# A change to a kernel

A Trainium2 kernel in Tile. Each change is traced through the code before it is run; then its result is given, and at the end why.

## The inputs

The reference program's inputs, by name, type and shape:

~~~text
L0_attn_x: float32 [16, 512, 128]
L0_attn_Wq: float32 [128, 128]
L0_attn_Wk: float32 [128, 32]
L0_attn_Wv: float32 [128, 32]
L0_attn_Wo: float32 [128, 128]
L0_ffn_Win: float32 [128, 64]
L0_ffn_bin_: float32 [64]
L0_ffn_W1: float32 [64, 16]
L0_ffn_b1: float32 [64, 16]
L0_ffn_W2: float32 [64, 16]
L0_ffn_b2: float32 [64]
L0_ffn_Wout: float32 [64, 128]
L0_ffn_bout: float32 [128]
L1_attn_W_toP: float32 [128, 64]
L1_attn_W_U: float32 [128, 64, 4]
L1_attn_W_F: float32 [128, 64]
L1_attn_W_V: float32 [64, 4]
L1_attn_W_lam: float32 [64, 64]
L1_attn_B_mat: float32 [64, 64]
L1_attn_C_mat: float32 [64, 64]
L1_attn_W_fromP: float32 [64, 128]
L1_ffn_gate_w: float32 [8, 128]
L1_ffn_w1: float32 [8, 128, 512]
L1_ffn_w2: float32 [8, 512, 128]
~~~

## The kernel

This version passes the check below.

~~~python
from contextlib import ExitStack
import concourse.bass as bass
import concourse.tile as tile
from concourse import mybir
from concourse.masks import make_causal_mask, make_identity
from concourse._compat import with_exitstack
F32 = mybir.dt.float32
U32 = mybir.dt.uint32
BF16 = mybir.dt.bfloat16
AF = mybir.ActivationFunctionType
ALU = mybir.AluOpType
AX = mybir.AxisListType
P = 128
S = 512
NT = S // P
D = 128
M = 64
HALF = 8
HD = 8
NR = 4
NG = 4
NH = NR * NG
NQP = 10
NKP = 3
MXR = 96
E = 8
F = 512
NF = F // P
CAP = 128
GB = 8
AHEAD = 5
EPS = 1e-5
NEG = -1.0e30
@with_exitstack
def tile_macaron(
    ctx: ExitStack,
    tc: tile.TileContext,
    x_in, wq_in, wk_in, wv_in, wo_in,
    win_in, bin_in, kw1_in, kb1_in, kw2_in, kb2_in, wout_in, bout_in,
    wtop_in, wu_in, wf_in, wvv_in, wlam_in, bmat_in, cmat_in, wfrom_in,
    gate_in, mw1_in, mw2_in,
    rope_in, rows_in,
    out,
):
    nc = tc.nc
    B = x_in.shape[0]
    PSUM = bass.MemoryType.PSUM
    const = ctx.enter_context(tc.tile_pool(name="const", bufs=1))
    x = []
    for b in range(B):
        xt = const.tile([P, NT, D], F32, name=f"x{b}")
        x.append(xt)
    def load(b):
        nc.sync.dma_start(out=x[b], in_=x_in[b].rearrange("(c p) d -> p c d", p=P))
    load(0)
    xnd = [tc.dram_tile([S, D], F32, name=f"xnd{b}") for b in range(B)]
    ident = const.tile([P, P], F32, name="ident")
    make_identity(nc, ident)
    mhalf = const.tile([P, NT], F32, name="mhalf")
    nc.gpsimd.memset(mhalf, -0.5)
    gate_sb = const.tile([E, D], F32, name="gate_sb")
    nc.scalar.dma_start(out=gate_sb, in_=gate_in)
    gateT = const.tile([D, E], F32, name="gateT")
    NG2 = B // GB
    scores = [const.tile([P, NT, GB, E], F32, name=f"scores{g}") for g in range(NG2)]
    tokT = [const.tile([CAP, GB * E], F32, name=f"tokT{g}") for g in range(NG2)]
    tokI = [const.tile([CAP, GB * E], U32, name=f"tokI{g}") for g in range(NG2)]
    gainT = [const.tile([CAP, GB * E], F32, name=f"gainT{g}") for g in range(NG2)]
    with ExitStack() as ph:
        cst = ph.enter_context(tc.tile_pool(name="p1_const", bufs=1))
        small = ph.enter_context(tc.tile_pool(name="p1_small", bufs=4))
        w2p = ph.enter_context(tc.tile_pool(name="p1_w2", bufs=2))
        w1p = ph.enter_context(tc.tile_pool(name="p1_w1", bufs=1))
        vap = ph.enter_context(tc.tile_pool(name="p1_va", bufs=3))
        hp = ph.enter_context(tc.tile_pool(name="p1_h", bufs=5))
        ptp = ph.enter_context(tc.tile_pool(name="p1_pt", bufs=2))
        mm = ph.enter_context(tc.tile_pool(name="p1_mm", bufs=2, space=PSUM))
        avp = ph.enter_context(tc.tile_pool(name="p1_av", bufs=1, space=PSUM))
        kap = ph.enter_context(tc.tile_pool(name="p1_ka", bufs=1, space=PSUM))
        scp = ph.enter_context(tc.tile_pool(name="p1_sc", bufs=2, space=PSUM))
        stp = ph.enter_context(tc.tile_pool(name="p1_st", bufs=2, space=PSUM))
        qkp = ph.enter_context(tc.tile_pool(name="qk", bufs=1))
        rtp = ph.enter_context(tc.tile_pool(name="rt", bufs=1))
        win = cst.tile([D, 2, M], F32, name="win")
        binc = cst.tile([P, 1], F32, name="binc")
        kw1 = cst.tile([P, HALF], F32, name="kw1")
        kb1 = cst.tile([P, HALF], F32, name="kb1")
        kw2 = cst.tile([P, HALF], F32, name="kw2")
        for a in range(2):
            rows = slice(a * M, (a + 1) * M)
            cols = slice(a * HALF, (a + 1) * HALF)
            nc.scalar.dma_start(out=win[:, a, :], in_=win_in)
            nc.scalar.dma_start(out=binc[rows, :], in_=bin_in.unsqueeze(1))
            nc.scalar.dma_start(out=kw1[rows, :], in_=kw1_in[:, cols])
            nc.scalar.dma_start(out=kb1[rows, :], in_=kb1_in[:, cols])
            nc.scalar.dma_start(out=kw2[rows, :], in_=kw2_in[:, cols])
        kb2 = cst.tile([M, 1], F32, name="kb2")
        nc.scalar.dma_start(out=kb2, in_=kb2_in.unsqueeze(1))
        wout = cst.tile([P, D], F32, name="wout")
        for a in range(2):
            nc.scalar.dma_start(out=wout[a * M : (a + 1) * M, :], in_=wout_in)
        bout = cst.tile([1, D], F32, name="bout")
        nc.scalar.dma_start(out=bout, in_=bout_in.unsqueeze(0))
        rbias = cst.tile([P, HALF], F32, name="rbias")
        w2w = cst.tile([P, HALF, D], F32, name="w2w")
        ones = cst.tile([1, P], F32, name="ones1")
        onec = cst.tile([P, 1], F32, name="onec")
        kcr = cst.tile([1, D], F32, name="kcr")
        kcst = cst.tile([P, D], F32, name="kcst")
        KR = NR * HD
        wq = cst.tile([D, NH, HD], F32, name="wq")
        nc.sync.dma_start(out=wq, in_=wq_in.rearrange("k (h d) -> k h d", d=HD))
        wk = cst.tile([D, 2, NR, HD], F32, name="wk")
        nc.sync.dma_start(out=wk[:, 0, :, :], in_=wk_in.rearrange("k (h d) -> k h d", d=HD))
        wv = cst.tile([D, KR], F32, name="wv")
        nc.sync.dma_start(out=wv, in_=wv_in)
        wo = cst.tile([D, D], F32, name="wo")
        nc.sync.dma_start(out=wo, in_=wo_in)
        rope = cst.tile([P, 2, S], F32, name="rope")
        nc.sync.dma_start(out=rope, in_=rope_in)
        for b in range(1, B):
            load(b)
        hh = HD // 2
        wqr = cst.tile([D, NH, HD], F32, name="wqr")
        identb = cst.tile([P, P], BF16, name="identb")
        causal = cst.tile([P, P], BF16, name="causal")
        QP = [qkp.tile([P, NG, S], BF16, name=f"qp{i}", tag=f"qp{i}") for i in range(NQP)]
        KP = [qkp.tile([P, NR, S], BF16, name=f"kp{i}", tag=f"kp{i}") for i in range(NKP)]
        ROWS = slice(0, MXR + 3)
        def packed(b):
            return [QP[(NR * b + r) % NQP] for r in range(NR)], KP[b % NKP]
        wlam = cst.tile([P, P], F32, name="wlam")
        nc.gpsimd.memset(wlam, 0.0)
        for a in range(2):
            rows = slice(a * M, (a + 1) * M)
            nc.sync.dma_start(out=wlam[rows, rows], in_=wlam_in)
        wf = cst.tile([D, M], F32, name="wf")
        nc.sync.dma_start(out=wf, in_=wf_in)
        lbias = cst.tile([P, 1], F32, name="lbias")
        wb = cst.tile([D, M], F32, name="wb")
        wx = cst.tile([D, D], F32, name="wx")
        wc = cst.tile([P, D], F32, name="wc")
        ph.enter_context(tc.manual_schedule(engines={
            mybir.EngineType.PE, mybir.EngineType.Activation, mybir.EngineType.DVE, mybir.EngineType.Pool}))
        def step(g):
            return g is not None and next(g, g) is not g
        def run(g):
            while step(g):
                pass
        held, kan_held = [0], [0]
        def bank(shape, dtype, name):
            while held[0] == 2:
                yield
            held[0] += 1
            return mm.tile(shape, dtype, name=name, tag="mm")
        def freed():
            held[0] -= 1
        def together(*gs):
            got, live = [None] * len(gs), list(enumerate(gs))
            while live:
                left = []
                for i, g in live:
                    try:
                        next(g)
                        left.append((i, g))
                    except StopIteration as end:
                        got[i] = end.value
                live = left
                if live:
                    yield
            return got
        def norm(xt, name="kan_xT", pool=None):
            st = small.tile([P, NT, 6], F32, name="ln_st")
            mv = small.tile([P, NT, 2], F32, name="ln_mv")
            for c in range(NT):
                nc.vector.bn_stats(out=st[:, c, :], in_=xt[:, c, :])
            yield
            for c in range(NT):
                nc.vector.bn_aggr(out=mv[:, c, :], in_=st[:, c, :])
            rstd = small.tile([P, NT], F32, name="ln_rstd")
            nc.vector.tensor_scalar_add(rstd, mv[:, :, 1], EPS)
            nc.gpsimd.tensor_tensor(rstd, rstd, mhalf, ALU.pow)
            yield
            yield
            xl = w2p.tile([P, NT, D], F32, name="kan_x")
            for c in range(NT):
                nc.vector.tensor_scalar(xl[:, c, :], xt[:, c, :], mv[:, c, 0:1], rstd[:, c : c + 1],
                                        ALU.subtract, ALU.mult)
            yield
            yield
            xT = yield from turned(xl, name, pool or w2p)
            return xl, xT
        def turned(src, name, pool):
            ps = yield from bank([P, NT, P], F32, "ps_t")
            for c in range(NT):
                nc.tensor.transpose(ps[:, c, :], src[:, c, :], ident)
            yield
            dst = pool.tile([P, S], F32, name=name)
            nc.scalar.copy(dst, ps.rearrange("p c q -> p (c q)"))
            freed()
            yield
            return dst
        def kan(b):
            _, xT = yield from norm(x[b])
            nc.gpsimd.tensor_tensor(x[b], x[b], kcst.unsqueeze(1).to_broadcast([P, NT, D]), ALU.add)
            ps = yield from bank([P, S], F32, "ps_s")
            nc.tensor.matmul(ps, lhsT=win.rearrange("d a m -> d (a m)"), rhs=xT, start=True, stop=True)
            yield
            sk = w2p.tile([P, S], F32, name="kan_s")
            nc.scalar.copy(sk, ps)
            freed()
            yield
            while kan_held[0]:
                yield
            kan_held[0] = 1
            po = kap.tile([P, NT, D], F32, name="ps_ko")
            hs = []
            for t in range(HALF + 1):
                if t < HALF:
                    h = hp.tile([P, S], F32, name="kan_h")
                    nc.scalar.activation(h, sk, AF.Relu, bias=rbias[:, t : t + 1], scale=kw1[:, t : t + 1])
                    hs.append(h)
                if t > 0:
                    u = t - 1
                    for c in range(NT):
                        nc.tensor.matmul(po[:, c, :], lhsT=hs[u][:, bass.ts(c, P)], rhs=w2w[:, u, :],
                                         start=(u == 0 and c == 0), stop=(u == HALF - 1), skip_group_check=True)
                yield
                yield
            nc.vector.tensor_add(x[b], po, x[b])
            kan_held[0] = 0
            yield
        def parts(r, dst, copies):
            copies(dst[:, 0, :], r)
            yield
            nc.gpsimd.tensor_tensor(r, r, dst[:, 0, :], ALU.subtract)
            yield
            copies(dst[:, 1, :], r)
            yield
            nc.gpsimd.tensor_tensor(dst[:, 2, :], r, dst[:, 1, :], ALU.subtract)
            yield
        def spread(part, heads, name):
            scr = tc.dram_tile([3, HD, heads, S], BF16, name=name)
            for i in range(3):
                nc.sync.dma_start(out=scr[i].rearrange("d h t -> h d t"), in_=part[:, i, :])
            return scr
        def attn_in(b, st):
            _, xT = yield from norm(x[b])
            pk = yield from bank([2 * KR, S], F32, "ps_pk")
            nc.tensor.matmul(pk, lhsT=wk.rearrange("k w h d -> k (w h d)"), rhs=xT, start=True, stop=True)
            yield
            ka = w1p.tile([KR, S], F32, name="rope_ka")
            nc.vector.tensor_mul(ka, pk[0:KR, :], rope[0:KR, 0, :])
            kb = w1p.tile([KR, S], F32, name="rope_kb")
            nc.vector.tensor_mul(kb, pk[KR : 2 * KR, :], rope[KR : 2 * KR, 1, :])
            freed()
            pa = yield from bank([P, S], F32, "ps_pa")
            nc.tensor.matmul(pa, lhsT=wq.rearrange("k h d -> k (h d)"), rhs=xT, start=True, stop=True)
            yield
            nc.gpsimd.tensor_tensor(ka, ka, kb, ALU.add)
            ta = w1p.tile([P, S], F32, name="rope_a")
            nc.vector.tensor_mul(ta, pa, rope[:, 0, :])
            freed()
            pb = yield from bank([P, S], F32, "ps_pb")
            nc.tensor.matmul(pb, lhsT=wqr.rearrange("k h d -> k (h d)"), rhs=xT, start=True, stop=True)
            yield
            tb = w1p.tile([P, S], F32, name="rope_b")
            nc.vector.tensor_mul(tb, pb, rope[:, 1, :])
            freed()
            pv = yield from bank([P, NT, KR], F32, "ps_v")
            for c in range(NT):
                nc.tensor.matmul(pv[:, c, :], lhsT=xT[:, bass.ts(c, P)], rhs=wv, start=True, stop=True)
            yield
            nc.gpsimd.tensor_tensor(ta, ta, tb, ALU.add)
            kpart = w1p.tile([KR, 3, S], BF16, name="kpart")
            kp_steps = parts(ka, kpart, nc.gpsimd.tensor_copy)
            step(kp_steps)
            va = vap.tile([P, NT, NR, 32], F32, name="va")
            nc.gpsimd.memset(va[:, :, :, HD:32], 0.0)
            nc.gpsimd.memset(va[:, :, :, HD : HD + 1], 1.0)
            nc.vector.tensor_copy(va[:, :, :, 0:HD], pv.rearrange("p c (r d) -> p c r d", d=HD))
            freed()
            st["va"] = va
            yield
            qpart = w1p.tile([P, 3, S], BF16, name="qpart")
            qp_steps = parts(ta, qpart, nc.scalar.copy)
            while step(qp_steps):
                step(kp_steps)
                yield
            run(kp_steps)
            qp, kp = packed(b)
            ks = spread(kpart, NR, f"ks{b}")
            qs = spread(qpart, NH, f"qs{b}")
            N = 3 * HD
            for j in range(3):
                nc.sync.dma_start(
                    out=kp[j * N : (j + 1) * N, :, :],
                    in_=ks[j].rearrange("d r t -> d (r t)").unsqueeze(0).to_broadcast([3, HD, NR * S]),
                )
            for r in range(NR):
                while taken[0] < NR * b + r - NQP + 1:
                    yield
                src = qs[:, :, r * NG : (r + 1) * NG, :].rearrange("i d h t -> (i d) (h t)")
                nc.sync.dma_start(out=qp[r][0 : 3 * N, :, :],
                                  in_=src.unsqueeze(0).to_broadcast([3, N, NG * S]))
            yield
        def prepare():
            nc.vector.scalar_tensor_tensor(rbias, in0=kw1, scalar=binc, in1=kb1, op0=ALU.mult, op1=ALU.add)
            nc.gpsimd.memset(ones, 1.0)
            nc.gpsimd.memset(onec, 1.0)
            psc = yield from bank([1, D], F32, "ps_kc")
            nc.tensor.matmul(psc, lhsT=kb2, rhs=wout[0:M, :], start=True, stop=True)
            nc.vector.tensor_add(kcr, psc, bout)
            freed()
            yield
            psc = yield from bank([P, D], F32, "ps_kc2")
            nc.tensor.matmul(psc, lhsT=ones, rhs=kcr, start=True, stop=True)
            nc.vector.tensor_scalar_mul(kcst, psc, 0.5)
            freed()
            for u in range(HALF):
                nc.vector.tensor_scalar(w2w[:, u, :], wout, kw2[:, u : u + 1], 0.5, ALU.mult, ALU.mult)
                if u == HALF // 2:
                    yield
            yield
            nc.vector.tensor_copy(wqr[:, :, 0:hh], wq[:, :, hh:HD])
            nc.vector.tensor_copy(wqr[:, :, hh:HD], wq[:, :, 0:hh])
            nc.vector.tensor_copy(wk[:, 1, :, 0:hh], wk[:, 0, :, hh:HD])
            nc.vector.tensor_copy(wk[:, 1, :, hh:HD], wk[:, 0, :, 0:hh])
            make_identity(nc, identb)
            make_causal_mask(nc, causal, NEG)
            yield
            for i in range(NQP):
                nc.gpsimd.memset(QP[i][MXR - 32 : MXR, :, :], 0.0)
                if i < NKP:
                    nc.vector.memset(KP[i][MXR - 32 : MXR, :, :], 0.0)
                    nc.vector.memset(KP[i][MXR : MXR + 3, :, :], 1.0)
                yield
            psg = yield from bank([D, E], F32, "ps_gate")
            nc.tensor.transpose(psg, gate_sb, ident[0:E, 0:E])
            nc.vector.tensor_copy(gateT, psg)
            freed()
            yield
        def stage_in(b, st):
            yield from kan(b)
            yield from attn_in(b, st)
        BANKS = [(3, (0,)), (3, (1,)), (3, (2,)), (3, (3,)), (2, (0,)), (2, (1,)), (2, (2,)), (2, (3,)),
                 (1, (0, 1)), (1, (2, 3)), (0, (0, 1, 2, 3))]
        def in_bank(ps, gs):
            return ps.rearrange("p (u w) -> p u w", w=S // len(gs))
        def maxima(b, st):
            qp, kp = packed(b)
            for half in range(2):
                mneg = w2p.tile([P, NT, NH // 2], F32, name="mneg")
                for r in (2 * half, 2 * half + 1):
                    for c, gs in BANKS:
                        n = (c + 1) * P
                        v = in_bank(scp.tile([P, S], F32, name="ps_sc"), gs)
                        nc.tensor.matmul(v[:, :, n - P : n], lhsT=identb,
                                         rhs=causal.unsqueeze(1).to_broadcast([P, len(gs), P]),
                                         start=True, stop=False, skip_group_check=True)
                        for u, g in enumerate(gs):
                            nc.tensor.matmul(v[:, u, 0:n], lhsT=qp[r][0 : 9 * HD, g, bass.ts(c, P)],
                                             rhs=kp[0 : 9 * HD, r, 0:n],
                                             start=False, stop=(u == len(gs) - 1), skip_group_check=True)
                        h = (r % 2) * NG + gs[0]
                        nc.vector.tensor_reduce(mneg[:, c, h : h + len(gs)], v[:, :, 0:n], AX.X, ALU.max, negate=True)
                        yield
                sides.append(max_rows(b, half, mneg))
        def max_rows(b, half, mneg):
            H2 = NH // 2
            ms = w2p.tile([P, NT, 3, H2], BF16, name="ms")
            r = w2p.tile([P, NT, H2], F32, name="ms_r")
            nc.vector.tensor_copy(ms[:, :, 0, :], mneg)
            nc.vector.tensor_sub(r, mneg, ms[:, :, 0, :])
            nc.vector.tensor_copy(ms[:, :, 1, :], r)
            nc.vector.tensor_sub(ms[:, :, 2, :], r, ms[:, :, 1, :])
            yield
            yield
            pm = yield from bank([3 * H2, NT, P], BF16, "ps_m")
            for c in range(NT):
                nc.tensor.transpose(pm[:, c, :], ms[:, c, :, :].rearrange("p i h -> p (i h)"), identb)
            yield
            mr = w2p.tile([3 * H2, S], BF16, name="mr")
            nc.vector.tensor_copy(mr, pm.rearrange("p c q -> p (c q)"))
            freed()
            scr = tc.dram_tile([3, H2, S], BF16, name=f"ms{b}_{half}")
            nc.sync.dma_start(out=scr.rearrange("i h t -> (i h) t"), in_=mr)
            for k in range(2):
                nc.sync.dma_start(out=packed(b)[0][2 * half + k][MXR : MXR + 3, :, :],
                                  in_=scr[:, k * NG : (k + 1) * NG, :])
            yield
        OFF = [0, 512, 896, 1152]
        def weights(b, st):
            qp, kp = packed(b)
            st["pt"] = {}
            for r in range(NR):
                pt = ptp.tile([P, NG, 1280], F32, name="pt")
                st["pt"][r] = pt
                for c, gs in BANKS:
                    c = NT - 1 - c
                    n = S - c * P
                    v = in_bank(stp.tile([P, S], F32, name="ps_st"), gs)
                    for u, g in enumerate(gs):
                        nc.tensor.matmul(v[:, u, 0:n], lhsT=kp[ROWS, r, bass.ts(c, P)],
                                         rhs=qp[r][ROWS, g, c * P : S], start=True, stop=True)
                    o = pt[:, gs[0] : gs[0] + len(gs), OFF[c] : OFF[c] + n]
                    nc.scalar.activation(o, v[:, :, 0:n], AF.Exp, scale=HD ** -0.5)
                    dg = o[:, :, 0:P]
                    nc.gpsimd.affine_select(out=dg, in_=dg, compare_op=ALU.is_ge, fill=0.0, base=0,
                                            pattern=[[0, len(gs)], [1, P]], channel_multiplier=-1)
                    if c == NT - 1:
                        taken[0] = NR * b + r + 1
                    yield
        def outputs(b, st, r):
            pt, va, y = st["pt"].pop(r), st["va"], st["y"]
            yield
            yield
            po = avp.tile([P, S], F32, name="ps_av")
            for c in range(NT):
                n = S - c * P
                for g in range(NG):
                    nc.tensor.matmul(po[32 * g : 32 * g + 32, c * P : S], lhsT=va[:, c, r, :],
                                     rhs=pt[:, g, OFF[c] : OFF[c] + n], start=(c == 0), stop=(c == NT - 1))
                yield
            oT = w2p.tile([P, NT, P], F32, name="oT")
            nc.scalar.copy(oT.rearrange("p c q -> p (c q)"), po)
            yield
            pq = yield from bank([P, NT, NG, 32], F32, "ps_oq")
            for c in range(NT):
                nc.tensor.transpose(pq[:, c, :, :].rearrange("p r w -> p (r w)"), oT[:, c, :], ident)
            yield
            rd = small.tile([P, NT, NG, 1], F32, name="rden")
            nc.vector.reciprocal(rd, pq[:, :, :, HD : HD + 1])
            nc.vector.tensor_mul(y[:, :, r, :, :], pq[:, :, :, 0:HD], rd.to_broadcast([P, NT, NG, HD]))
            freed()
            st["out"].append(r)
            yield
        def stage_out(b, st):
            yT = yield from turned(st["y"].rearrange("p c r g d -> p c (r g d)"), "yT", w1p)
            po = yield from bank([P, NT, D], F32, "ps_o")
            for c in range(NT):
                nc.tensor.matmul(po[:, c, :], lhsT=yT[:, bass.ts(c, P)], rhs=wo, start=True, stop=True)
            yield
            nc.vector.tensor_add(x[b], po, x[b])
            freed()
            yield
            yield from kan(b)
            yield from gated(0, b)
        scored = [0, 0]
        routed = set()
        done = [0]
        hurry = [False]
        def gated(k, b):
            xn, xT = yield from norm(x[b])
            nc.sync.dma_start(out=xnd[b].rearrange("(c p) d -> p c d", p=P), in_=xn)
            ps = yield from bank([P, NT, E], F32, "ps_g")
            for c in range(NT):
                nc.tensor.matmul(ps[:, c, :], lhsT=xT[:, bass.ts(c, P)], rhs=gateT, start=True, stop=True)
            yield
            nc.vector.tensor_copy(scores[b // GB][:, :, b % GB, :], ps)
            freed()
            scored[k] += 1
            yield
        def routing(k, g):
            while scored[k] < (g + 1) * GB:
                yield
            N = GB * E
            sc3 = scores[g].rearrange("p c b e -> p (c b) e")
            mx = rtp.tile([P, NT * GB], F32, name="mx")
            probs = rtp.tile([P, NT, N], F32, name="probs")
            pr3 = probs.rearrange("p c (b e) -> p (c b) e", e=E)
            wide = [P, NT * GB, E]
            nc.vector.tensor_reduce(mx, sc3, AX.X, ALU.max)
            nc.vector.tensor_sub(pr3, sc3, mx.unsqueeze(2).to_broadcast(wide))
            yield
            nc.scalar.activation(pr3, pr3, AF.Exp)
            yield
            yield
            sm = rtp.tile([P, NT * GB], F32, name="sm")
            nc.vector.tensor_reduce(sm, pr3, AX.X, ALU.add)
            nc.vector.reciprocal(sm, sm)
            nc.vector.tensor_mul(pr3, pr3, sm.unsqueeze(2).to_broadcast(wide))
            yield
            yield
            ps = yield from bank([N, NT, P], F32, "ps_p")
            for c in range(NT):
                nc.tensor.transpose(ps[:, c, :], probs[:, c, :], ident)
            yield
            wk = rtp.tile([N, S], F32, name="wk")
            nc.vector.tensor_copy(wk, ps.rearrange("n c q -> n (c q)"))
            freed()
            gain = rtp.tile([N, CAP], F32, name="gain")
            tok = rtp.tile([N, CAP], U32, name="tok")
            for i in range(CAP // 8):
                m8 = gain[:, bass.ts(i, 8)]
                for op in range(3):
                    if op == 0:
                        nc.vector.max(out=m8, in_=wk)
                    elif op == 1:
                        nc.vector.max_index(tok[:, bass.ts(i, 8)], m8, wk)
                    else:
                        nc.vector.match_replace(out=wk, in_to_replace=m8, in_values=wk, imm_value=-1.0)
                    yield
                    if not hurry[0]:
                        yield
                        yield
                        yield
            tokf = rtp.tile([N, CAP], F32, name="tokf")
            nc.vector.tensor_copy(tokf, tok)
            yield
            ps = yield from bank([P, 2, N], F32, "ps_r")
            nc.tensor.transpose(ps[:, 0, :], tokf, ident[0:N, 0:N])
            nc.tensor.transpose(ps[:, 1, :], gain, ident[0:N, 0:N])
            yield
            nc.vector.tensor_copy(tokI[g], ps[:, 0, :])
            nc.vector.tensor_copy(tokT[g], ps[:, 0, :])
            nc.vector.tensor_scalar_mul(gainT[g], ps[:, 1, :], 0.5)
            freed()
            routed.add((k, g))
            yield
        final = [(NR * (B - 1) + r) % NQP for r in range(NR)]
        mw1, mw2, xgs, xins = [], [], [], []
        def expert_weights():
            homes = [f"qp{i}" for i in range(NQP) if i not in final]
            homes += [f"kp{i}" for i in range(NKP) if i != (B - 1) % NKP]
            for e in range(0, E, 2):
                w1 = qkp.tile([D, 2, F], F32, name=f"mw1_{e}", tag=homes[e])
                w2 = qkp.tile([P, 2, NF, D], F32, name=f"mw2_{e}", tag=homes[e + 1])
                for i in range(2):
                    nc.sync.dma_start(out=w1[:, i, :], in_=mw1_in[e + i])
                    nc.sync.dma_start(out=w2[:, i, :, :], in_=mw2_in[e + i].rearrange("(c p) d -> p c d", p=P))
                    mw1.append(w1[:, i, :])
                    mw2.append(w2[:, i, :, :])
        order = [(k, b, e) for k in range(2) for b in range(B) for e in range(E)]
        begun, fetched, moved = [0], [0], [0]
        def fetch():
            for i, (k, b, e) in enumerate(order):
                g, n = b // GB, (b % GB) * E + e
                while (k, g) not in routed or i >= moved[0] + 2 * E or taken[0] < NR * (B - 1) + min(i // E, 1) + 1:
                    yield
                if i in (0, E):
                    xgs.append(qkp.tile([CAP, E, D], F32, name=f"xg{i}", tag=f"qp{final[i // E]}"))
                nc.gpsimd.indirect_dma_start(
                    out=xgs[i // E % 2][:, e, :], out_offset=None, in_=xnd[b],
                    in_offset=bass.IndirectOffsetOnAxis(ap=tokI[g][:, n : n + 1], axis=0),
                )
                fetched[0] += 1
                yield
        def dispatch():
            while taken[0] < NR * B:
                yield
            for i, (k, b, e) in enumerate(order):
                while i >= fetched[0] or i > begun[0] + AHEAD:
                    yield
                if i in (0, E):
                    xins.append(qkp.tile([D, E, CAP], F32, name=f"xin{i}", tag=f"qp{final[2 + i // E]}"))
                ps = yield from bank([D, CAP], F32, "ps_x")
                nc.tensor.transpose(ps, xgs[i // E % 2][:, e, :], ident)
                yield
                copy = nc.vector.tensor_copy if e % 2 else nc.scalar.copy
                copy(xins[i // E % 2][:, e, :], ps)
                freed()
                moved[0] += 1
        def experts():
            mo = ptp.tile([P, 10, S], F32, name="mo", tag="pt")
            hs = [mo[:, i, :].rearrange("p (f j) -> p f j", f=NF) for i in range(4)]
            sels = [mo[:, 4 + i, :] for i in range(4)]
            yes = [mo[:, 8, bass.ts(i, D)] for i in range(4)]
            iota = mo[:, 9, :]
            nc.gpsimd.iota(iota, pattern=[[1, S]], base=0, channel_multiplier=0,
                           allow_small_or_imprecise_dtypes=True)
            line, acc = [None, None, None], None
            sides.append(dispatch())
            while begun[0] < len(order) or any(line):
                now = None
                if begun[0] < moved[0]:
                    i = begun[0]
                    now = order[i] + (i % 4,)
                    k, b, e, u = now
                    begun[0] += 1
                    pst = scp.tile([P, NF, CAP], F32, name="ps_h", tag="ps_sc")
                    for f in range(NF):
                        nc.tensor.matmul(pst[:, f, :], lhsT=mw1[e][:, bass.ts(f, P)],
                                         rhs=xins[i // E % 2][:, e, :], start=True, stop=True)
                    nc.scalar.activation(hs[u], pst, AF.Gelu)
                yield
                if line[1]:
                    k, b, e, u = line[1]
                    g, n = b // GB, (b % GB) * E + e
                    nc.vector.tensor_scalar(sels[u], iota, tokT[g][:, n : n + 1], None, ALU.is_equal)
                    py = stp.tile([CAP, D], F32, name="ps_y", tag="ps_st")
                    for f in range(NF):
                        nc.tensor.matmul(py, lhsT=hs[u][:, f, :], rhs=mw2[e][:, f, :],
                                         start=(f == 0), stop=(f == NF - 1))
                    nc.scalar.activation(yes[u], py, AF.Copy, scale=gainT[g][:, n : n + 1])
                yield
                if line[2]:
                    k, b, e, u = line[2]
                    if e == 0:
                        acc = avp.tile([P, NT, D], F32, name="acc", tag="ps_av")
                    for c in range(NT):
                        nc.tensor.matmul(acc[:, c, :], lhsT=sels[u][:, bass.ts(c, P)], rhs=yes[u],
                                         start=(e == 0 and c == 0), stop=(e == E - 1),
                                         skip_group_check=True)
                    if e == E - 1:
                        nc.vector.tensor_add(x[b], acc, x[b])
                        if k == 0:
                            done[0] += 1
                        else:
                            nc.sync.dma_start(out=out[b].rearrange("(c p) d -> p c d", p=P), in_=x[b])
                yield
                line = [now] + line[:2]
        def folded():
            tmp = w2p.tile([P, 2, M, 4], F32, name="wu", tag="kan_s")
            wu, wvb = tmp[:, 0, :, :], tmp[:, 1, :, :]
            nc.sync.dma_start(out=wu, in_=wu_in)
            nc.sync.dma_start(out=wvb.rearrange("p m a -> p (m a)"),
                              in_=wvv_in.rearrange("m a -> (m a)").partition_broadcast(P))
            tm2 = w2p.tile([P, S], F32, name="wtmp", tag="oT")
            weff, bmat, cmat, cT = (tm2[:, bass.ts(i, M)] for i in range(4))
            wfrom, weffT = tm2[:, 2 * P : 3 * P], tm2[:, 3 * P : 4 * P]
            nc.sync.dma_start(out=weff, in_=wtop_in)
            nc.sync.dma_start(out=bmat[0:M, :], in_=bmat_in)
            nc.sync.dma_start(out=cmat[0:M, :], in_=cmat_in)
            nc.sync.dma_start(out=wfrom[0:M, :], in_=wfrom_in)
            for _ in range(4):
                yield
            nc.vector.tensor_mul(wu, wu, wvb)
            ws = wvb.rearrange("p m a -> p (m a)")[:, 0:M]
            nc.vector.tensor_reduce(ws, wu, AX.X, ALU.add)
            nc.vector.tensor_add(weff, weff, ws)
            yield
            ps = yield from bank([P, 4, P], F32, "ps_w")
            nc.tensor.transpose(ps[0:M, 0, :], weff, ident)
            nc.tensor.transpose(ps[0:M, 1, 0:M], cmat[0:M, :], ident[0:M, 0:M])
            nc.tensor.matmul(ps[:, 2, 0:1], lhsT=wlam, rhs=onec, start=True, stop=True)
            yield
            nc.vector.tensor_copy(weffT[0:M, :], ps[0:M, 0, :])
            nc.vector.tensor_copy(cT[0:M, :], ps[0:M, 1, 0:M])
            nc.vector.tensor_scalar_mul(lbias, ps[:, 2, 0:1], 0.25)
            freed()
            yield
            ps = yield from bank([P, 4, P], F32, "ps_w2")
            nc.tensor.matmul(ps[:, 0, 0:M], lhsT=weffT[0:M, :], rhs=bmat[0:M, :], start=True, stop=True)
            nc.tensor.matmul(ps[:, 1, :], lhsT=weffT[0:M, :], rhs=wfrom[0:M, :], start=True, stop=True)
            nc.tensor.matmul(ps[0:M, 2, :], lhsT=cT[0:M, :], rhs=wfrom[0:M, :], start=True, stop=True)
            yield
            nc.vector.tensor_copy(wb, ps[:, 0, 0:M])
            nc.vector.tensor_copy(wx, ps[:, 1, :])
            for a in range(2):
                nc.vector.tensor_copy(wc[a * M : (a + 1) * M, :], ps[0:M, 2, :])
            freed()
            yield
        def recurrence(pair):
            half = [slice(a * M, (a + 1) * M) for a in range(2)]
            rows = (2 * pair, 2 * pair + 1)
            xTs = yield from together(*(norm(x[b], f"rope_{'ab'[a]}", w1p) for a, b in enumerate(rows)))
            xTs = [xT for _, xT in xTs]
            pf = yield from bank([P, S], F32, "ps_f")
            for a in range(2):
                nc.tensor.matmul(pf[half[a], :], lhsT=wf, rhs=xTs[a], start=True, stop=True)
            yield
            fg = w2p.tile([P, S], F32, name="fg", tag="kan_s")
            nc.scalar.activation(fg, pf, AF.Tanh, scale=0.5)
            freed()
            yield
            pl = yield from bank([P, S], F32, "ps_l")
            nc.tensor.matmul(pl, lhsT=wlam, rhs=fg, start=True, stop=True)
            yield
            lam = w2p.tile([P, S], F32, name="lam", tag="oT")
            nc.scalar.activation(lam, pl, AF.Tanh, bias=lbias, scale=0.25)
            freed()
            yield
            nc.vector.tensor_scalar(lam, lam, 0.5, 0.5, ALU.mult, ALU.add)
            pu = yield from bank([P, S], F32, "ps_u")
            for a in range(2):
                nc.tensor.matmul(pu[half[a], :], lhsT=wb, rhs=xTs[a], start=True, stop=True)
            yield
            s = w2p.tile([P, S], F32, name="s", tag="y")
            nc.vector.tensor_tensor_scan(s, lam, pu, 0.0, ALU.mult, ALU.add)
            freed()
            yield
            def leave(a, b):
                po = yield from bank([P, NT, D], F32, "ps_h2")
                for c in range(NT):
                    nc.tensor.matmul(po[:, c, :], lhsT=xTs[a][:, bass.ts(c, P)], rhs=wx, start=True, stop=False)
                    nc.tensor.matmul(po[:, c, :], lhsT=s[half[a], bass.ts(c, P)], rhs=wc[half[a], :],
                                     start=False, stop=True)
                    if c == 1:
                        yield
                yield
                nc.vector.tensor_add(x[b], po, x[b])
                freed()
                yield
                yield from gated(1, b)
            yield from together(*(leave(a, b) for a, b in enumerate(rows)))
        def recurrences():
            while scored[0] < B:
                yield
            for pair in range(B // 2):
                while done[0] < 2 * pair + 2:
                    yield
                yield from recurrence(pair)
        taken = [0]
        sts = [dict() for _ in range(B)]
        sides = []
        TURNS = NR * len(BANKS)
        def turn():
            sides[:] = [g for g in sides if step(g)]
        def finish(*gs):
            while any(g in sides for g in gs):
                turn()
        first = stage_in(0, sts[0])
        step(first)
        sides.append(prepare())
        sides.append(first)
        for _ in range(18):
            turn()
        second = stage_in(1, sts[1])
        sides.append(second)
        finish(first)
        into = second
        for b in range(-1, B):
            if b == 2:
                sides.append(folded())
                sides.extend(routing(k, g) for k in range(2) for g in range(NG2))
            if b == B - 1:
                expert_weights()
                sides.append(fetch())
            wts = weights(b, sts[b]) if b >= 0 else None
            mxs = maxima(b + 1, sts[b + 1]) if b + 1 < B else None
            if b >= 0:
                sts[b]["y"] = w2p.tile([P, NT, NR, NG, HD], F32, name="y")
                sts[b]["out"] = []
            for i in range(TURNS):
                step(wts)
                step(mxs)
                if b >= 0 and i and i % len(BANKS) == 0:
                    sides.append(outputs(b, sts[b], i // len(BANKS) - 1))
                if b > 0 and i == 13:
                    sides.append(stage_out(b - 1, sts[b - 1]))
                if b + 3 < B and i == TURNS - 12:
                    ahead = stage_in(b + 3, sts[b + 3])
                    sides.append(ahead)
                turn()
            step(mxs)
            if b >= 0:
                sides.append(outputs(b, sts[b], NR - 1))
            if b + 2 < B:
                finish(into)
                into = ahead
        hurry[0] = True
        while len(sts[B - 1]["out"]) < NR:
            turn()
        sides.append(stage_out(B - 1, sts[B - 1]))
        sides.append(recurrences())
        main = experts()
        while step(main):
            turn()
_INS = [
    "L0_attn_x", "L0_attn_Wq", "L0_attn_Wk", "L0_attn_Wv", "L0_attn_Wo",
    "L0_ffn_Win", "L0_ffn_bin_", "L0_ffn_W1", "L0_ffn_b1", "L0_ffn_W2", "L0_ffn_b2",
    "L0_ffn_Wout", "L0_ffn_bout",
    "L1_attn_W_toP", "L1_attn_W_U", "L1_attn_W_F", "L1_attn_W_V", "L1_attn_W_lam",
    "L1_attn_B_mat", "L1_attn_C_mat", "L1_attn_W_fromP",
    "L1_ffn_gate_w", "L1_ffn_w1", "L1_ffn_w2",
]
_OUTS = [((16, 512, 128), "float32")]
def _constants():
    import numpy as np
    f = np.float32
    half = HD // 2
    inv = (f(1.0) / np.power(f(10000.0), np.arange(half, dtype=f) / f(half))).astype(f)
    fr = (np.arange(S, dtype=f)[None, :] * inv[:, None]).astype(f)
    cos, sin = np.cos(fr).astype(f), np.sin(fr).astype(f)
    d = np.arange(P) % HD
    rope = np.stack([cos[d % half], np.where((d < half)[:, None], -sin[d % half], sin[d % half])], axis=1)
    w = np.arange(P) % 32
    rows = np.stack(
        [w // 8 == g for g in range(NG)] + [w < 16, w == 16, w >= 16, w == 0], axis=1
    )
    return {"rope": np.ascontiguousarray(rope, dtype=f), "rows": np.ascontiguousarray(rows.astype(f))}
def kernel(**inputs):
    import numpy as _np
    import concourse.bacc as _bacc
    import concourse.tile as _tile
    from concourse import mybir as _mybir
    from concourse.bass_utils import run_bass_kernel_spmd as _run
    nc = _bacc.Bacc("TRN2", target_bir_lowering=False, num_devices=1)
    given = {name: _np.ascontiguousarray(inputs[name]) for name in _INS}
    given.update(_constants())
    arrays, args = {}, []
    for name, a in given.items():
        arrays[f"in_{name}_dram"] = a
        args.append(nc.dram_tensor(f"in_{name}_dram", a.shape, _mybir.dt.from_np(a.dtype), kind="ExternalInput").ap())
    for i, (shape, dtype) in enumerate(_OUTS):
        dt = _mybir.dt.from_np(_np.dtype(dtype))
        args.append(nc.dram_tensor(f"out_{i}_dram", shape, dt, kind="ExternalOutput").ap())
    with _tile.TileContext(nc) as tc:
        tile_macaron(tc, *args)
    r = _run(nc, [arrays], core_ids=[0])
    got = tuple(r.results[0][f"out_{i}_dram"] for i in range(len(_OUTS)))
    return got[0]
~~~

## The check

Each version is built for the chip and then run in the instruction-level simulator with its race detector on. The run must end, and the outputs must be finite and agree with the reference within bounds. A version can fail by a data race, a semaphore race, a deadlock, NaN or inf, wrong values, a read of memory that it has not written, or a refusal by the build. The simulator fills memory that was never written with NaN and refuses most reads of bytes that still belong to an earlier tile. Tile gives a tile its slot at its first write; tiles of one tag take their slots in the order in which the code first writes them, while other ready work may be reordered; a deadlock over slots is found when the kernel is built. The race detector takes semaphore waits and drains, with what follows from them, as order. Queue order serves between TensorE's matmuls and transposes, except in the row-tile case below; on another engine it does not order a compute instruction's write after an earlier compute instruction's read, whatever the distance. It also counts as data races, when nothing orders them, two engines on one PSUM bank and 32-partition quadrant, reads included; two matmuls from different row tiles of one tiling mode into one bank and quadrant; and two Pool instructions in which different Q7 cores both read or both write the same 16 partitions, the cores being counted from each operand's start partition. A wait on an engine's compute instruction covers its earlier compute instructions. Most reads of SBUF or PSUM bytes last written under another tensor's name are refused, padding included.

## Change 1, to the kernel above

~~~diff
--- before.py
+++ after.py
@@ -59,7 +59,6 @@
     mhalf = const.tile([P, NT], F32, name="mhalf")
     nc.gpsimd.memset(mhalf, -0.5)
     gate_sb = const.tile([E, D], F32, name="gate_sb")
-    nc.scalar.dma_start(out=gate_sb, in_=gate_in)
     gateT = const.tile([D, E], F32, name="gateT")
     NG2 = B // GB
     scores = [const.tile([P, NT, GB, E], F32, name=f"scores{g}") for g in range(NG2)]
@@ -86,21 +85,18 @@
         kw1 = cst.tile([P, HALF], F32, name="kw1")
         kb1 = cst.tile([P, HALF], F32, name="kb1")
         kw2 = cst.tile([P, HALF], F32, name="kw2")
-        for a in range(2):
-            rows = slice(a * M, (a + 1) * M)
-            cols = slice(a * HALF, (a + 1) * HALF)
-            nc.scalar.dma_start(out=win[:, a, :], in_=win_in)
-            nc.scalar.dma_start(out=binc[rows, :], in_=bin_in.unsqueeze(1))
-            nc.scalar.dma_start(out=kw1[rows, :], in_=kw1_in[:, cols])
-            nc.scalar.dma_start(out=kb1[rows, :], in_=kb1_in[:, cols])
-            nc.scalar.dma_start(out=kw2[rows, :], in_=kw2_in[:, cols])
+        nc.scalar.dma_start(out=win, in_=win_in.unsqueeze(1).to_broadcast([D, 2, M]))
+        nc.scalar.dma_start(out=kw1, in_=kw1_in.rearrange("m (a h) -> a m h", a=2))
+        nc.scalar.dma_start(out=binc, in_=bin_in.unsqueeze(0).to_broadcast([2, M]))
+        nc.scalar.dma_start(out=kb1, in_=kb1_in.rearrange("m (a h) -> a m h", a=2))
+        nc.scalar.dma_start(out=kw2, in_=kw2_in.rearrange("m (a h) -> a m h", a=2))
         kb2 = cst.tile([M, 1], F32, name="kb2")
         nc.scalar.dma_start(out=kb2, in_=kb2_in.unsqueeze(1))
         wout = cst.tile([P, D], F32, name="wout")
-        for a in range(2):
-            nc.scalar.dma_start(out=wout[a * M : (a + 1) * M, :], in_=wout_in)
+        nc.scalar.dma_start(out=wout, in_=wout_in.unsqueeze(0).to_broadcast([2, M, D]))
         bout = cst.tile([1, D], F32, name="bout")
         nc.scalar.dma_start(out=bout, in_=bout_in.unsqueeze(0))
+        nc.scalar.dma_start(out=gate_sb, in_=gate_in)
         rbias = cst.tile([P, HALF], F32, name="rbias")
         w2w = cst.tile([P, HALF, D], F32, name="w2w")
         ones = cst.tile([1, P], F32, name="ones1")
@@ -202,7 +198,6 @@
             return dst
         def kan(b):
             _, xT = yield from norm(x[b])
-            nc.gpsimd.tensor_tensor(x[b], x[b], kcst.unsqueeze(1).to_broadcast([P, NT, D]), ALU.add)
             ps = yield from bank([P, S], F32, "ps_s")
             nc.tensor.matmul(ps, lhsT=win.rearrange("d a m -> d (a m)"), rhs=xT, start=True, stop=True)
             yield
@@ -220,6 +215,8 @@
                     h = hp.tile([P, S], F32, name="kan_h")
                     nc.scalar.activation(h, sk, AF.Relu, bias=rbias[:, t : t + 1], scale=kw1[:, t : t + 1])
                     hs.append(h)
+                if t == 1:
+                    nc.gpsimd.tensor_tensor(x[b], x[b], kcst.unsqueeze(1).to_broadcast([P, NT, D]), ALU.add)
                 if t > 0:
                     u = t - 1
                     for c in range(NT):
@@ -340,8 +337,21 @@
             nc.vector.tensor_copy(gateT, psg)
             freed()
             yield
+        begun_in, through = set(), set()
+        filling = [True]
+        def kan_in(b):
+            if b not in begun_in:
+                begun_in.add(b)
+                yield from kan(b)
+                through.add(b)
+            while b not in through:
+                yield
+        def forward():
+            for b in range(2, B):
+                if filling[0]:
+                    yield from kan_in(b)
         def stage_in(b, st):
-            yield from kan(b)
+            yield from kan_in(b)
             yield from attn_in(b, st)
         BANKS = [(3, (0,)), (3, (1,)), (3, (2,)), (3, (3,)), (2, (0,)), (2, (1,)), (2, (2,)), (2, (3,)),
                  (1, (0, 1)), (1, (2, 3)), (0, (0, 1, 2, 3))]
@@ -711,14 +721,16 @@
             while any(g in sides for g in gs):
                 turn()
         first = stage_in(0, sts[0])
-        step(first)
+        for _ in range(8):
+            step(first)
         sides.append(prepare())
         sides.append(first)
-        for _ in range(18):
+        for _ in range(12):
             turn()
         second = stage_in(1, sts[1])
         sides.append(second)
-        finish(first)
+        sides.append(forward())
+        finish(first, second)
         into = second
         for b in range(-1, B):
             if b == 2:
@@ -727,6 +739,7 @@
             if b == B - 1:
                 expert_weights()
                 sides.append(fetch())
+            filling[0] = b < 0
             wts = weights(b, sts[b]) if b >= 0 else None
             mxs = maxima(b + 1, sts[b + 1]) if b + 1 < B else None
             if b >= 0:
~~~

### Trace

1. The hunks in the diff's order.
- `gate_sb` is loaded later on the same queue.
- Ten per-half loads plus two of `wout` become six: `win`, `kw1`, `binc`, `kb1`, `kw2`, `wout`, with broadcast or rearranged DRAM sources.
- In `kan`, the Pool add of `kcst` into `x[b]` moves from after `norm` to `t == 1`.
- New `kan_in`, `forward`, `begun_in`, `through`, `filling`; `stage_in` now calls `kan_in`. This touches tags `kan_x`, `kan_xT`, `kan_s`, `kan_h`, `ps_ko`, `mm`, and by timing everything in `attn_in`, including `va`.
- Driver: 8 steps of `first`, 12 turns, `forward()` in `sides`, `finish(first, second)`.
- `filling[0] = b < 0` at the head of each `b`.

2. Are the merged loads correct? `kw1_in` is [64, 16]; `"m (a h) -> a m h"` with a=2 gives [2, 64, 8], which walks into partition a*64+m, as the two old loads did. `binc` takes [2, 64] into 128 partitions, `wout` [2, 64, 128] into [128, 128], `win` [128, 2, 64]. Source and destination shapes differ in all but `win`, but the counts match (1024, 128, 16384). The passing `qp[r][0 : 3 * N, :, :]` load likewise puts a [3, 24, 2048] source into [72, 4, 512]. The destinations keep partitions on dim 0, and the repeats are on the source, which the Trainium skill's DMA page allows. `gate_sb` is read only in `prepare`, after its load. These close.

3. Do `rbias`, `kcst` and `w2w` have writers before their readers? Steps of `first`: 1 `bn_stats`, 2 `bn_aggr`, 3 empty, 4 `xl`, 5 empty, 6 transposes, 7 copy, 8 matmul of `ps_s`. So the eight early steps read only `x`, `mhalf`, `ident` and `win`. Turn 1: `prepare` writes `rbias` and `kcr` (bank count 2 at most); `first` copies `sk`. Turn 2: `prepare` writes `kcst` and `w2w` 0 to 4, then `first` runs t=0, reading `rbias`. Turn 4 is t=1, reading `kcst` and `w2w[:, 0, :]`. Closed by `prepare` standing before `first` in `sides`. `x[b]` gets `kcst` once, before `nc.vector.tensor_add(x[b], po, x[b])`.

4. Could the memsets of `QP` rows 64 to 95 land after the loads of rows 0 to 71? `prepare` does `QP[0]` at turn 5 and `QP[9]` at turn 14. `first` ends its KAN at turn 20 (`kan_held[0] = 0`) and starts `attn_in` at turn 21. The loads come later. Closed.

5. Can three KANs exhaust `kan_s` (two slots) or `ps_ko` (one)? `sk` of batch 0 is last read at t=7, turn 16. `second` and `forward` both start at turn 13 and write `sk` at turn 21: two live. `kan_held` lets `second` in at turn 22 and `forward` with batch 2 at turn 40. `forward` is sequential, so batch 3 starts near turn 59, after batch 1 is done. `kan_xT` of `attn_in(0)` lives from turn 27 to 31, when the two others are past their `ps_s` matmul. At most two are live. Closed.

6. Where does `forward` stop? `attn_in(1)` runs from turn 41 and ends near turn 60; then `b = -1` adds 44 turns with `filling` true. Batch 2 is through near turn 59, batch 3 near 87, and batch 4 is in progress as `b = 0` begins near 104. So when `stage_in(2)` and `stage_in(3)` are started, `kan_in` returns at once and `attn_in` starts 28 or so turns earlier than before.

7. Does the earlier `attn_in` still fit its rings? `va` has `bufs=3`: `va = vap.tile([P, NT, NR, 32], F32, name="va")`. Batches 0, 1 and 2 take the three slots, so batch 3 needs the slot of batch 0, which is free only after every `outputs(0, r)`.
`stage_in(3)` is appended at `b = 0`, `i == TURNS - 12` = 32, and its first step is that same turn. Steps: 1 stats, 2, 3, 4 `xl`, 5, 6 transposes, 7 copy, 8 `pk`, 9 `pa`, 10 `pb`, 11 `pv`, 12 the memsets of `va`. Step 12 is i = 43.
Bank stalls: `outputs(0, 2)`, appended at i = 33, takes a bank at i = 40 and frees it at 41, beside the single bank of `attn_in`; the count never blocks. `max_rows(1, 0)` starts at i = 22 and is finished well before. `attn_in(2)` waited for `taken` to reach 2 (i = 21) and is also done.

8. Where are the last reads of `va` of batch 0? `sides.append(outputs(b, sts[b], NR - 1))` comes after the 44 turns. `finish(into)` there waits for `stage_in(2)`, already over, so it adds no turn. `outputs(0, 3)` yields at `b = 1`, i = 0 and i = 1, and issues `lhsT=va[:, c, r, :]` at i = 2 to 5. The first write of batch 3's `va` is therefore traced before those reads. The Pool memset waits for a release that depends on later PE matmuls.

9. Is that wait only a delay, or a cycle? Pool, PE, DVE and Activation are in `manual_schedule`, so each keeps the order of the code. After the memset, DVE has `nc.vector.tensor_copy(va[:, :, :, 0:HD], ...)`, stuck behind the memset and the slot. Behind it on DVE stand the `tensor_reduce` instructions of `maxima(2)`. `ps_sc` has two slots: the matmuls at i = 0 and i = 1 fill them, and their reduces cannot run. At i = 2 `step(mxs)` precedes `turn()`, so the third `ps_sc` matmul stands on PE ahead of the first matmul of `outputs(0, 3)`. It waits for DVE. The chain closes: PE waits for the DVE reduce, DVE for the `va` copy, the copy for Pool's memset, the memset for batch 0's slot, the slot for PE matmuls behind the blocked one.

10. Would the old code meet this? There `stage_in(3)` first spent about 28 steps in `kan(3)`, putting the `va` write near i = 27 of `b = 1`, after the reads at i = 2 to 5. The skipped KAN removed that distance. A stall of a few turns would be needed to escape, and step 7 finds none.

11. Remaining place: `qp` loads are still gated by `while taken[0] < NR * b + r - NQP + 1`, so the `QP` buffers are safe. The `kan_in` wait ends because `forward` stays in `sides` until its current batch completes.

12. Ranking: the loads, the moved add and the KAN rings hold. The fault is the fourth `va`, first written one turn before `outputs(0, 3)` even exists, and the fixed engine orders make it a cycle on every schedule. The build's slot search should report a deadlock before anything runs.

Verdict before the run: it deadlocks (chance of passing: 6 in 100).

### Result

The version deadlocked.

~~~text
DeadlockException: Deadlock detected!
Tile mw1_6_12894 (needed by I-12896, InstDMACopy from kernel.py::540) is waiting for a slot of tag 'kp1' of pool 'qk' (bufs=1); all of that tag's slots are held by kp1_214.
Tile mw1_0_12876 (needed by I-12878, InstDMACopy from kernel.py::540) is waiting for a slot of tag 'qp4' of pool 'qk' (bufs=1); all of that tag's slots are held by qp4_207.
Tile mw2_0_12877 (needed by I-12879, InstDMACopy from kernel.py::541) is waiting for a slot of tag 'qp5' of pool 'qk' (bufs=1); all of that tag's slots are held by qp5_208.
Tile mw2_6_12895 (needed by I-12897, InstDMACopy from kernel.py::541) is waiting for a slot of tag 'kp2' of pool 'qk' (bufs=1); all of that tag's slots are held by kp2_215.
Tile mw1_2_12882 (needed by I-12884, InstDMACopy from kernel.py::540) is waiting for a slot of tag 'qp6' of pool 'qk' (bufs=1); all of that tag's slots are held by qp6_209.
Tile mw2_2_12883 (needed by I-12885, InstDMACopy from kernel.py::541) is waiting for a slot of tag 'qp7' of pool 'qk' (bufs=1); all of that tag's slots are held by qp7_210.
Tile mw1_4_12888 (needed by I-12890, InstDMACopy from kernel.py::540) is waiting for a slot of tag 'qp8' of pool 'qk' (bufs=1); all of that tag's slots are held by qp8_211.
Tile mw2_4_12889 (needed by I-12891, InstDMACopy from kernel.py::541) is waiting for a slot of tag 'qp9' of pool 'qk' (bufs=1); all of that tag's slots are held by qp9_212.
Tile va_1678 (needed by I-1681, InstTensorCopy from kernel.py::278) is waiting for a slot of tag 'va' (without tag= or offset=, a tile's tag is its name) of pool 'p1_va' (bufs=3); all of that tag's slots are held by va_1060, va_490, va_622.
Tile ps_sc_1716 (needed by I-1717, InstMatmult from kernel.py::368) is waiting for a slot of tag 'ps_sc' (without tag= or offset=, a tile's tag is its name) of pool 'p1_sc' (bufs=2); all of that tag's slots are held by ps_sc_1689, ps_sc_1706.
[cut]
~~~

## Trying a fix

Steps 7 to 9 found this. `va_1678` is batch 3's tile; `va_490`, `va_622` and `va_1060` are those of batches 0, 1 and 2, and `ps_sc_1716` closes the cycle. The repair must place the fourth `va` after `outputs(0, 3)`; a wait does so without more SBUF.

~~~diff
--- before.py
+++ after.py
@@ -265,4 +265,6 @@
             nc.vector.tensor_mul(tb, pb, rope[:, 1, :])
             freed()
+            while b >= 3 and len(sts[b - 3]["out"]) < NR:
+                yield
             pv = yield from bank([P, NT, KR], F32, "ps_v")
             for c in range(NT):
~~~

Each `outputs` appends to `st["out"]` after its last read of `va`, so the fourth tile's release no longer stands behind its waiter; batch 4 meets the same wait. No bank is held there. The new risk is `kan_xT`, kept longer: batch 3 resumes near turn 9, before `stage_out(0)` at 13, and batch 4 shares its two slots only with `gated(0, 0)`. A shift hidden after this point remains possible, but the counts fit. Chance of passing: 85 in 100.

The patched version passed the check.

The run confirms that the wait ends the deadlock and that the merged loads give right values; the patched version was not run on a chip, and the moved add was not tested alone. The patch cures the fault. It gives up the overlap of the later part of batch 3's `attn_in` with `outputs(0, 3)`, and of batch 4's with `outputs(1, 3)`. "The repair must place the fourth `va` after `outputs(0, 3)`" is too strong: `bufs=4` for `p1_va`, for 2 KiB more per partition, would also remove this wait if SBUF has room for it; that was not run.

## Why change 1 failed

A tile of a full ring is written only after the last reads of a tile that holds one of its slots, here the oldest one, and under `manual_schedule` a listed engine never passes a blocked instruction. The reads that free a slot must therefore be traced before any instruction that waits for it can block their engine. Before the change the 28 or so turns of `kan(3)` kept the fourth write behind those reads.

On a chip. The build stops while the instructions are being ordered, so no program exists and nothing reaches a chip.

The trace in hindsight. The forecast was right. Steps 7 to 9 decided it: a fourth write traced before the reads that free its slot, with a full `ps_sc` between them.

Step 9 is false in one link: "the copy for Pool's memset". The memsets write `HD:32` and `HD : HD + 1`, the copy `0:HD`, so they do not overlap. The message has the copy I-1681 itself waiting for the slot. The cycle stands without that link.

The failing result settles that no stall moved the write past the reads. It says nothing of the merged loads in step 2; the patched version, which keeps them and passed, does.

To carry over. When a change lets a generator skip work under fixed engine orders, recount at which turn its later tiles are first written, and check that the reads releasing one of the ring's slots, here the oldest, are traced before that write or, if they come after it, that nothing held up by the write can block their engine ahead of them.
